# A change to a kernel

A Trainium2 kernel in Tile. Each change is traced through the code before it is run; then its result is given, and at the end why.

## The kernel

This version passes the check below.

~~~python
from contextlib import ExitStack
import concourse.bass as bass
import concourse.tile as tile
from concourse import mybir
from concourse.bass import ds, ts
from concourse._compat import with_exitstack
F32 = mybir.dt.float32
I32 = mybir.dt.int32
AF = mybir.ActivationFunctionType
ALU = mybir.AluOpType
PSUM = bass.MemoryType.PSUM
P = 128
D = 64
EPS = 1e-8
CH = 512
S = 32
CD = 2 * CH
LPB = 90
ROWS = 5
LAG = 9
XR = 8
IDX = 3
SIDES = (1, 3, 4, 5, 6, 7)
SOMETIMES = 5
EACH = 3
MOST = 1
LOAD = 24
SPLIT = 0.5
ROW = 4 * D
U8 = mybir.dt.uint8
@with_exitstack
def din_kernel(
    ctx: ExitStack,
    tc: tile.TileContext,
    r_user: bass.AP,
    r_hist: bass.AP,
    r_item: bass.AP,
    r_cate: bass.AP,
    u_emb: bass.AP,
    i_emb: bass.AP,
    c_emb: bass.AP,
    au_W1: bass.AP,
    au_b1: bass.AP,
    au_alpha: bass.AP,
    au_W2: bass.AP,
    au_b2: bass.AP,
    W1: bass.AP,
    b1: bass.AP,
    alpha1: bass.AP,
    W2: bass.AP,
    b2: bass.AP,
    alpha2: bass.AP,
    W3: bass.AP,
    b3: bass.AP,
    out: bass.AP,
):
    nc = tc.nc
    L, B = r_hist.shape
    NT = B // P
    TD = 2 * CD // P
    ND = NT // TD
    V = i_emb.shape[0]
    A = au_W1.shape[1]
    Z1, Z2, ZO = W1.shape[1], W2.shape[1], W3.shape[1]
    ZA = P // 2
    ZB = Z1 - ZA
    NS = len(SIDES)
    serial = iter(range(10**6))
    NC = NT - NS
    BODY = L - L % LPB if L > LPB else 0
    STATS = nc.vector.BN_STATS_DIM
    const = ctx.enter_context(tc.tile_pool(name="const", bufs=1))
    small = ctx.enter_context(tc.tile_pool(name="small", bufs=2))
    psum = ctx.enter_context(tc.tile_pool(name="psum", bufs=1, space=PSUM))
    def make(name, *shape, dt=F32):
        return const.tile(list(shape), dt, name=name)
    def col(v):
        return v.rearrange("(p o) -> p o", o=1)
    def quarter(e, g, n=S):
        return slice((2 * e + g) * S, (2 * e + g) * S + n)
    def column(c, n):
        if c in SIDES and n == TD - 1:
            return NC + SIDES.index(c)
        return c * TD + n - sum(s < c for s in SIDES)
    def columns(v):
        return v[: NC * P].rearrange("(p n) -> p n", n=NC)
    px = psum.tile([P, CD], F32, name="px")
    ph = psum.tile([P, CD], F32, name="ph")
    pg = psum.tile([P, CD], F32, name="pg")
    wb = psum.tile([P, CD], F32, name="wb")
    rows = [make(f"rows{i}", P, TD, D) for i in range(ROWS)]
    hT = [make(f"hT{i}", P, CD) for i in range(LAG)]
    xs = [make(f"xs{i}", P, CD) for i in range(XR)]
    itT = [make(f"itT{c}", P, CD) for c in range(ND)]
    curT = [make(f"curT{c}", P, CD) for c in range(ND)]
    hm = make("hm", P, CD)
    y = make("y", P, CD)
    ucT = [make(f"ucT{i}", P, CD) for i in range(4)]
    idx = [make(f"idx{i}", P, NC, dt=I32) for i in range(IDX)]
    ids = [make(f"ids{i}", P, NC, dt=I32) for i in range(2)]
    side = [make(f"side{i}", P, D) for i in range(3)]
    landed = [tc.alloc_semaphore(f"landed{i}") for i in range(3)]
    addrs = make("addrs", 2 * S + 1, NS * P, dt=I32)
    sidx = [make(f"sidx{i}", P, 1, dt=I32) for i in range(IDX)]
    addr = [addrs[i * S : i * S + 1] for i in range(3)]
    stats = [make(f"st{i}", P, 2 * ND, STATS) for i in range(3)]
    rstds = [make(f"rs{i}", P, 1) for i in range(3)]
    shifts = [make(f"sh{i}", P, 1) for i in range(3)]
    def gather(dst, ids, n, table):
        nc.gpsimd.indirect_dma_start(
            out=dst[:, n, :],
            out_offset=None,
            in_=table,
            in_offset=bass.IndirectOffsetOnAxis(ap=ids, axis=0),
        )
    def load_hist_ids(i, l):
        nc.sync.dma_start(
            idx[i], r_hist[ds(l, 1), : NC * P].rearrange("l (p n) -> p (l n)", n=NC)
        )
    def load_side_ids(i, l):
        j = column(SOMETIMES, TD - 1)
        nc.sync.dma_start(sidx[i], r_hist[ds(l, 1), j * P : (j + 1) * P].rearrange("l p -> p l"))
    def load_addresses(i, v):
        nc.sync.dma_start(addr[i], v[:, NC * P :])
    def scale_addresses(i):
        nc.vector.tensor_scalar_mul(addr[i], addr[i], ROW)
    def by_tile(t, i):
        return t[:, ts(i, CH)].rearrange("p (n t) -> p n t", t=S)
    def transpose(dst, of, n=slice(0, TD)):
        for i in range(2):
            for e in range(2):
                nc.vector.transpose(by_tile(dst[ts(e, D)], i)[:, n], of[ts(i, D), n, ts(e, S)])
    def layer(dst, pairs, first=True, last=True):
        for i in range(2):
            for j, (lhsT, rhs) in enumerate(pairs):
                nc.tensor.matmul(
                    dst[:, ts(i, CH)], lhsT, rhs[:, ts(i, CH)],
                    start=(first and j == 0), stop=(last and j == len(pairs) - 1),
                    skip_group_check=not (first and last),
                )
    def scale_and_shift(mean, var, rstd, shift):
        p, n = mean.shape
        v = small.tile([P, n], F32, tag=f"v{n}", name="v")
        h = small.tile([P, n], F32, tag=f"h{n}", name="h")
        v, h = v[:p], h[:p]
        guess = 0x5F375A00 - (1 << 22) + (1 << 30)
        nc.vector.tensor_scalar(v, var, EPS, -0.5, ALU.add, ALU.mult)
        nc.vector.tensor_single_scalar(h.bitcast(I32), v.bitcast(I32), 1, ALU.logical_shift_right)
        nc.vector.tensor_scalar(
            rstd.bitcast(I32), h.bitcast(I32), -1.0, float(guess), ALU.mult, ALU.add
        )
        for _ in range(3):
            if n == 1:
                nc.vector.scalar_tensor_tensor(h, rstd, v, rstd, ALU.mult, ALU.mult)
            else:
                nc.vector.tensor_mul(h, rstd, rstd)
                nc.vector.tensor_mul(h, h, v)
            nc.vector.scalar_tensor_tensor(rstd, h, 1.5, rstd, ALU.add, ALU.mult)
        nc.vector.scalar_tensor_tensor(shift, mean, -1.0, rstd, ALU.mult, ALU.mult)
    blk_h = make("blk_h", P, P)
    blk_i = make("blk_i", P, P)
    blk_m = make("blk_m", P, P)
    blk_p = make("blk_p", P, P)
    blk_x = make("blk_x", P, P)
    unit = make("unit", P, P)
    au_w = make("au_w", P, 4, A)
    au_bias = make("au_bias", P, 1)
    au_al = make("au_al", P, 1)
    au_1al = make("au_1al", P, 1)
    au_w2 = make("au_w2", P, 1)
    au_bias2 = make("au_bias2", P, 1)
    halves = [(0, S), (S, A - S)]
    def attention_weights():
        for t in (blk_h, blk_i, blk_m, blk_p, au_bias, au_al, au_w2):
            nc.vector.memset(t, 0.0)
        nc.sync.dma_start(au_bias2, au_b2.partition_broadcast(P))
        for e in range(2):
            w = au_W1.rearrange("(g d) a -> d g a", d=D)[e * S : (e + 1) * S]
            for g in range(2):
                r = quarter(e, g)
                nc.sync.dma_start(au_w[r], w)
                for q, (a0, n) in enumerate(halves):
                    c, a = quarter(q, g, n), slice(a0, a0 + n)
                    nc.vector.tensor_add(blk_h[r, c], au_w[r, 0, a], au_w[r, 2, a])
                    nc.vector.tensor_sub(blk_i[r, c], au_w[r, 1, a], au_w[r, 2, a])
                    nc.vector.tensor_copy(blk_m[r, c], au_w[r, 3, a])
                    nc.vector.memset(blk_p[r, quarter(q, g)], 1.0)
        for g in range(2):
            for q, (a0, n) in enumerate(halves):
                r, a = quarter(q, g, n), slice(a0, a0 + n)
                nc.sync.dma_start(au_bias[r], col(au_b1)[a])
                nc.sync.dma_start(au_al[r], col(au_alpha)[a])
                nc.sync.dma_start(au_w2[r], au_W2[a])
        nc.vector.tensor_scalar(au_1al, au_al, -1.0, 1.0, ALU.mult, ALU.add)
        nc.vector.tensor_mul(au_1al, au_1al, au_w2)
        nc.vector.tensor_mul(au_al, au_al, au_w2)
        nc.vector.tensor_scalar_mul(blk_x, blk_p, au_al)
        nc.vector.tensor_scalar_mul(blk_p, blk_p, au_1al)
        nc.vector.tensor_copy(unit, lanes)
        nc.vector.tensor_single_scalar(unit, unit, float(P), ALU.is_equal)
    w1a = make("w1a", P, 4, P)
    w1b = make("w1b", P, 4, S)
    w2a = make("w2a", P, P)
    w2b = make("w2b", P, P)
    w3 = make("w3", P, 4, P)
    b1a = make("b1a", P, 1)
    b1b = make("b1b", S, 1)
    bias2 = make("bias2", P, 1)
    res = [make(f"res{i}", P, 4, TD, ZO) for i in range(2)]
    bias3 = make("bias3", P, ZO)
    ala, alb, al2 = make("ala", P, 1), make("alb", P, 1), make("al2", P, 1)
    al1a, al1b, al12 = make("al1a", P, 1), make("al1b", P, 1), make("al12", P, 1)
    same_a = make("same_a", P, P)
    same_b = make("same_b", P, P)
    lanes, lane = (ucT[i][:, :P].bitcast(I32) for i in range(2))
    def head_weights():
        for t in (w1a, w1b, w2a, w2b, w3, bias2, al2):
            nc.vector.memset(t, 0.0)
        w1 = W1.rearrange("(f d) z -> d f z", d=D)
        for e in range(2):
            for g in range(2):
                r, d = quarter(e, g), ts(e, S)
                for f in (slice(0, 2), slice(3, 4)):
                    nc.sync.dma_start(w1a[r, f, ts(g, ZA)], w1[d, f, :ZA])
                    nc.sync.dma_start(w1b[r, f, ts(g, ZB)], w1[d, f, ZA:])
        for g in range(2):
            nc.sync.dma_start(w1a[ts(g, D), 2, ts(g, ZA)], w1[:, 2, :ZA])
            nc.sync.dma_start(w1b[ts(g, D), 2, ts(g, ZB)], w1[:, 2, ZA:])
            nc.sync.dma_start(w2a[ts(g, ZA), g * ZA : g * ZA + Z2], W2[:ZA])
            nc.sync.dma_start(b1a[ts(g, ZA)], col(b1)[:ZA])
            nc.sync.dma_start(ala[ts(g, ZA)], col(alpha1)[:ZA])
            nc.sync.dma_start(b1b[ts(g, ZB)], col(b1)[ZA:])
            nc.sync.dma_start(bias2[g * ZA : g * ZA + Z2], col(b2))
            nc.sync.dma_start(al2[g * ZA : g * ZA + Z2], col(alpha2))
            for j in range(4):
                r = slice(j * S + g * ZB, j * S + (g + 1) * ZB)
                nc.sync.dma_start(w2b[r, g * ZA : g * ZA + Z2], W2[ZA:])
                w = j * S + g * ZO
                nc.sync.dma_start(w3[g * ZA : g * ZA + Z2, j, w : w + ZO], W3)
                nc.sync.dma_start(alb[r], col(alpha1)[ZA:])
        nc.sync.dma_start(bias3, b3.partition_broadcast(P))
        for t, u in ((ala, al1a), (alb, al1b), (al2, al12)):
            nc.vector.tensor_scalar(u, t, -1.0, 1.0, ALU.mult, ALU.add)
        for t, n in ((same_a, ZA), (same_b, ZB)):
            nc.vector.tensor_single_scalar(lane, lanes, n - 1, ALU.bitwise_and)
            nc.vector.tensor_copy(t, lane)
            nc.vector.tensor_scalar(t, t, 0.0, n / P, ALU.is_equal, ALU.mult)
    keys = {}
    def tiles_by_address(l):
        round_, i = divmod(l, EACH)
        first = round_ * (EACH * (NS - 1) + MOST) + i * (NS - 1) + min(i, MOST)
        return first, [j for j, c in enumerate(SIDES) if has_side(l * ND + c)]
    queues = ((mybir.EngineType.SP, nc.sync), (mybir.EngineType.Activation, nc.scalar))
    def shares(n, s, split):
        many = round(n * split)
        runs = []
        for r0, end in ((s * n, s * n + many), (s * n + many, (s + 1) * n)):
            loads = -(-(end - r0) // LOAD)
            at = [r0 + (end - r0) * i // loads for i in range(loads + 1)]
            runs.append(list(zip(at, at[1:])))
        return runs
    def ask(queue, runs, first, tiles, at, table):
        engine, issue = queues[queue]
        flat = table.rearrange("v d -> (v d)").bitcast(U8)
        def place_of(r):
            return tiles[r // P] * P + r % P
        for r0, end in runs:
            while r0 < end:
                many = end - r0
                while place_of(r0 + many - 1) != place_of(r0) + many - 1:
                    many -= 1
                _, loaded = nc.values_load_multi_w_load_instructions(
                    at[:, place_of(r0) : place_of(r0) + many],
                    engines=(engine,), min_val=0, max_val=ROW * (table.shape[0] - 1),
                    skip_runtime_bounds_check_because="the DMA checks the address against the table",
                )
                for r, a in enumerate(loaded, r0):
                    m, p = first + r // P, r % P
                    key = keys.setdefault(m, f"rows{next(serial)}")
                    dma = issue.dma_start(
                        side[m % 3].bitcast(U8)[p : p + 1],
                        flat[ds(a, ROW)].rearrange("(o d) -> o d", o=1),
                    ).then_inc(landed[m % 3], 16)
                    tc.no_tile_sem_insts.add(dma.ins.name)
                    tc.add_to_no_dep_group(key, dma.ins)
                r0 += many
    def ask_hist(k, queue, some):
        l, s = divmod(k, ND)
        first, tiles = tiles_by_address(l)
        runs = shares(len(tiles) * P // ND, s, SPLIT)[queue]
        ask(queue, runs[some], first, tiles, addr[l % 3], i_emb)
    def ask_all(s, split, first, n, at, table):
        for queue, runs in enumerate(shares(NS * P // ND, s, split)):
            runs = [(r0, min(end, n * P)) for r0, end in runs if r0 < n * P]
            ask(queue, runs, first, range(n), at, table)
    def await_rows(m):
        if m in keys:
            fence = nc.vector.wait_ge(landed[m % 3], 16 * P)
            tc.declare_fence(fence.ins, group=keys.pop(m))
            nc.vector.sem_clear(landed[m % 3])
    def has_side(k):
        l, c = divmod(k, ND)
        return c in SIDES and (c != SOMETIMES or l % EACH < MOST)
    def fetch(k):
        l, c = divmod(k, ND)
        for n in range(TD - has_side(k)):
            j = column(c, n)
            ids = sidx[l % IDX] if j >= NC else idx[l % IDX][:, j : j + 1]
            gather(rows[k % ROWS], ids, n, i_emb)
    def gate(k):
        i = k // ND % 3
        nc.scalar.activation(pg, xs[k % XR], AF.Sigmoid, bias=shifts[i], scale=rstds[i])
    def weights(k):
        nc.vector.tensor_mul(y, pg, xs[k % XR])
        layer(wb, [(blk_x, xs[k % XR]), (blk_p, y)])
    def weigh(k):
        nc.vector.scalar_tensor_tensor(wb, wb, au_bias2, hT[k % LAG], ALU.add, ALU.mult)
        nc.vector.tensor_add(curT[k % ND], wb, curT[k % ND])
    def hidden(k):
        nc.scalar.activation(xs[k % XR], px, AF.Identity, bias=au_bias)
    def measure(k):
        l, c = divmod(k, ND)
        for i in range(2):
            nc.vector.bn_stats(stats[l % 3][:, 2 * c + i, :], xs[k % XR][:, ts(i, CH)])
    def place(k):
        if has_side(k):
            l, c = divmod(k, ND)
            first, tiles = tiles_by_address(l)
            place_tile(k, first + tiles.index(SIDES.index(c)))
    def place_tile(k, m):
        await_rows(m)
        nc.vector.tensor_copy(rows[k % ROWS][:, TD - 1], side[m % 3])
    def fetch_all(k, c, ids, table):
        for n in range(TD - (c in SIDES)):
            j = column(c, n)
            gather(rows[k % ROWS], ids[:, j : j + 1], n, table)
    def turn(k):
        transpose(hT[k % LAG], rows[k % ROWS])
        layer(ph, [(unit, hT[k % LAG])])
        layer(px, [(blk_h, hT[k % LAG]), (blk_i, itT[k % ND])], last=False)
    def product(k):
        nc.vector.tensor_mul(hm, ph, itT[k % ND])
        layer(px, [(blk_m, hm)], first=False)
    def moments(l):
        i = l % 3
        mv = small.tile([P, 2], F32, tag="mv", name="mv")
        nc.vector.bn_aggr(mv, stats[i].rearrange("p c s -> p (c s)"))
        other = small.tile([P, 2], F32, tag="other", name="other")
        for q in range(2):
            for g in range(2):
                nc.vector.tensor_copy(other[quarter(q, g)], mv[quarter(q, 1 - g)])
        total = small.tile([P, 2], F32, tag="total", name="total")
        nc.vector.tensor_add(total, mv, other)
        mean = small.tile([P, 1], F32, tag="mean", name="mean")
        nc.vector.tensor_scalar_mul(mean, total[:, 0:1], 0.5)
        dev = small.tile([P, 1], F32, tag="dev", name="dev")
        nc.vector.tensor_sub(dev, mv[:, 0:1], mean)
        half = small.tile([P, 1], F32, tag="half", name="half")
        nc.vector.tensor_scalar_mul(half, total[:, 1:2], 0.5)
        var = small.tile([P, 1], F32, tag="var", name="var")
        nc.vector.scalar_tensor_tensor(var, dev, dev, half, ALU.mult, ALU.add)
        scale_and_shift(mean, var, rstds[i], shifts[i])
    def step(k, last=None, weighed=()):
        def has(j):
            return last is None or j <= last
        ends = (k - 2) % ND == ND - 1
        if has(k):
            fetch(k)
        if has(k - 2):
            hidden(k - 2)
            if ends:
                measure(k - 2)
                moments((k - 2) // ND)
        if has(k):
            ask_hist(k, 0, slice(None))
            ask_hist(k, 1, slice(0, 1))
        if k - LAG not in weighed:
            gate(k - LAG)
        if has(k):
            ask_hist(k, 1, slice(1, None))
        if has(k - 1):
            place(k - 1)
            turn(k - 1)
        if has(k - 2) and not ends:
            measure(k - 2)
        if has(k - 1):
            product(k - 1)
        if k - LAG not in weighed:
            weights(k - LAG)
            weigh(k - LAG)
    def steps(l0, n, end, then=None):
        for k in range(n * ND):
            l, c = divmod(k, ND)
            if c == 0 and l + 1 < end:
                load_hist_ids((l + 1) % IDX, l0 + l + 1)
                if (l + 1) % EACH >= MOST:
                    load_side_ids((l + 1) % IDX, l0 + l + 1)
            if c == 2 and (l + 1 < end or then is not None):
                load_addresses((l + 1) % 3, r_hist[ds(l0 + l + 1, 1)] if l + 1 < end else then)
            if c == 4 and (l + 1 < end or then is not None):
                scale_addresses((l + 1) % 3)
            step(k)
    V_C = c_emb.shape[0]
    NB = -(-V_C // P)
    PB = V_C // NB
    assert NB * PB == V_C
    HALVES = 2 * ND
    SPREAD = 6
    dram = ctx.enter_context(tc.tile_pool(name="dram", bufs=1, space=bass.MemoryType.DRAM))
    cs = [dram.tile([P, TD], I32, name=f"cs{c}") for c in range(ND)]
    catT = [dram.tile([P, CD], F32, name=f"catT{c}") for c in range(ND)]
    values = make("values", P, NB)
    table = curT[0][:PB, : NB * D].rearrange("p (b d) -> p b d", d=D)
    spread = [t[:PB].bitcast(I32) for t in hT[:SPREAD]]
    stages = [t[:, ts(i, CH)] for t in (y, ucT[2]) for i in range(2)]
    bank = [t[:, ts(i, CH)] for t in (px, ph, pg, wb) for i in range(2)]
    def order_categories():
        for c in range(ND):
            n, j = TD - (c in SIDES), column(c, 0)
            nc.scalar.dma_start(cs[c][:, :n], columns(r_cate)[:, j : j + n])
            if c in SIDES:
                j = column(c, TD - 1)
                nc.scalar.dma_start(cs[c][:, n:], col(r_cate[j * P : (j + 1) * P]))
        nc.scalar.dma_start(table, c_emb.rearrange("(b p) d -> p b d", p=PB))
    def spread_categories(q):
        c, i = divmod(q, 2)
        half = cs[c][ts(i, D)].rearrange("p n -> (p n)")
        nc.scalar.dma_start(spread[q % SPREAD], half.partition_broadcast(PB))
    def pick_categories(q):
        for b in range(NB):
            ones = xs[(q * NB + b) % XR][:PB]
            nc.vector.tensor_scalar(
                ones, spread[q % SPREAD], values[:PB, b : b + 1], None, ALU.is_equal
            )
            for g in range(2):
                nc.tensor.matmul(
                    bank[q % 8][ts(g, D)], table[:, b], ones[:, ts(g, CH)],
                    start=b == 0, stop=b == NB - 1, skip_group_check=True,
                )
        nc.scalar.copy(
            stages[q % 4].rearrange("p (n t) -> p n t", t=S),
            bank[q % 8].rearrange("p (t n) -> p n t", n=TD),
        )
    def store_categories(q):
        c, i = divmod(q, 2)
        nc.scalar.dma_start(catT[c][:, ts(i, CH)], stages[q % 4])
    with tc.manual_schedule():
        nc.sync.dma_start(ids[0], columns(r_item))
        load_addresses(2, r_item.rearrange("(o b) -> o b", o=1))
        nc.vector.memset(hm, 0.0)
        nc.scalar.copy(hT[SPREAD], hm)
        order_categories()
        load_hist_ids(0, 0)
        load_addresses(0, r_hist[0:1])
        nc.sync.dma_start(ids[1], columns(r_user))
        nc.gpsimd.iota(lanes, pattern=[[1, P]], base=P, channel_multiplier=-1)
        for q in range(SPREAD - 1):
            spread_categories(q)
        for b in range(NB):
            nc.vector.tensor_scalar(
                values[:, b : b + 1], lanes[:, 0:1], -1.0, float(P + b * PB), ALU.mult, ALU.add
            )
        scale_addresses(2)
        for t in (*hT[SPREAD + 1 :], *curT[1:]):
            nc.scalar.copy(t, hm)
        for c in range(ND + 1):
            if c < ND:
                fetch_all(c, c, ids[0], i_emb)
                ask_all(c, 0.56, -NS, NS, addr[2], i_emb)
                for q in (2 * c, 2 * c + 1):
                    pick_categories(q)
                    if q + SPREAD - 1 < HALVES:
                        spread_categories(q + SPREAD - 1)
                    if q:
                        store_categories(q - 1)
            if c == 0:
                attention_weights()
                scale_addresses(0)
            if c:
                if c - 1 in SIDES:
                    place_tile(c - 1, SIDES.index(c - 1) - NS)
                transpose(itT[c - 1], rows[(c - 1) % ROWS])
        store_categories(HALVES - 1)
        layer(px, [(blk_m, hm)])
        for t in xs:
            nc.scalar.copy(t, hm)
        for t in (*hT[:SPREAD], *side, curT[0], rows[-1 % ROWS]):
            nc.vector.memset(t, 0.0)
        for i in range(3):
            nc.vector.memset(rstds[i], 0.0)
            nc.vector.memset(shifts[i], 0.0)
        nc.vector.bn_stats(stats[-1 % 3][:, 0, :], hm[:, :CH])
        for c in range(1, 2 * ND):
            nc.vector.tensor_copy(stats[-1 % 3][:, c, :], stats[-1 % 3][:, 0, :])
        head_weights()
    if BODY:
        with tc.For_i(0, BODY, LPB) as l0:
            with tc.manual_schedule():
                steps(l0, LPB, LPB + 1)
                await_rows(tiles_by_address(LPB)[0] - 1)
    K = (L - BODY) * ND
    za = [hT[(K - LAG + c) % LAG] for c in range(ND)]
    zb = [xs[(K - XR + j) % XR] for j in range(2)]
    zst = [make(f"zst{i}", P, n, STATS) for i, n in enumerate((2 * ND, 4, 2 * ND))]
    def measure_head(i, j, t, h):
        nc.vector.bn_stats(zst[i][:, 2 * j + h, :], t[:, ts(h, CH)])
    sums = {}
    def leading(t, j, n):
        return t.rearrange("p (j c) -> p j c", c=CH)[:, j : j + n, 0]
    def start_moments(key, j, n, i, same):
        if j == 0:
            sums[key] = small.tile([P, n, 2], F32, tag=f"hmv{key}", name="hmv")
        mv = sums[key]
        nc.vector.bn_aggr(mv[:, j], zst[i].rearrange("p c s -> p (c s)"))
        nc.tensor.matmul(leading(pg, j, 1), same, mv[:, j, 0:1], start=True, stop=True)
    def end_moments(key, sames):
        n = len(sames)
        mv = sums[key]
        mean = leading(pg, 0, n)
        dev = small.tile([P, n], F32, tag=f"hdev{key}", name="hdev")
        nc.vector.tensor_sub(dev, mv[:, :, 0], mean)
        if n == 1:
            nc.vector.scalar_tensor_tensor(dev, dev, dev, mv[:, :, 1], ALU.mult, ALU.add)
        else:
            nc.vector.tensor_mul(dev, dev, dev)
            nc.vector.tensor_add(dev, dev, mv[:, :, 1])
        for j, same in enumerate(sames):
            nc.tensor.matmul(leading(wb, j, 1), same, dev[:, j : j + 1], start=True, stop=True)
        rstd = small.tile([P, n], F32, tag=f"hrstd{key}", name="hrstd")
        shift = small.tile([P, n], F32, tag=f"hshift{key}", name="hshift")
        scale_and_shift(mean, leading(wb, 0, n), rstd, shift)
        return [(rstd[:, j : j + 1], shift[:, j : j + 1]) for j in range(n)]
    user, category = ucT[:2], ucT[2:]
    def head_layer(pairs):
        layer(px, [(w1a[:, f], t) for f, t in pairs], last=False)
        layer(ph[:S], [(w1b[:, f], t) for f, t in pairs], last=False)
    def evacuate(dst, src, bias, i, j):
        for h in range(2):
            nc.scalar.activation(dst[:, ts(h, CH)], src[:, ts(h, CH)], AF.Identity, bias=bias)
            measure_head(i, j, dst, h)
    def head_units(c):
        evacuate(za[c], px, b1a, 0, c)
        if c == ND - 1:
            start_moments("z", 0, 2, 0, same_a)
        for h in range(2):
            nc.scalar.activation(
                zb[c // 4][ts(c % 4, S), ts(h, CH)], ph[:S, ts(h, CH)], AF.Identity, bias=b1b
            )
            if c % 4 == 3:
                measure_head(1, c // 4, zb[c // 4], h)
    with tc.manual_schedule():
        steps(BODY, L - BODY, L - BODY, r_user.rearrange("(o b) -> o b", o=1))
        U = addr[(L - BODY) % 3]
        j = column(SIDES[-1], TD - 1)
        nc.sync.dma_start(sidx[0], col(r_user[j * P : (j + 1) * P]))
        first = -(-tiles_by_address(L - BODY)[0] // 3) * 3
        weighed = {*range(-LAG, K - LAG), K, K + 1}
        for j in range(ND + 2):
            if j < ND:
                fetch_all(K + j, j, ids[1], u_emb)
                if j == SIDES[-1]:
                    gather(rows[(K + j) % ROWS], sidx[0], TD - 1, u_emb)
                nc.sync.dma_start(category[j % 2], catT[j])
            step(K + j, K - 1, weighed)
            weighed.add(K + j - LAG)
            left = [k for k in range(K) if k not in weighed]
            if j >= 2 and left:
                gate(left[0])
                weights(left[0])
                weigh(left[0])
                weighed.add(left[0])
            if j < ND:
                ask_all(j, SPLIT, first, NS - 1, U, u_emb)
            if 1 <= j <= ND:
                c = j - 1
                head_layer(((2, category[c % 2]), (1, itT[c]), (3, curT[c])))
                if c in SIDES[:-1]:
                    place_tile(K + c, first + SIDES.index(c))
                parts = (0, TD) if c < ND - 1 else (0, TD - 4, TD)
                for n in map(slice, parts, parts[1:]):
                    transpose(user[c % 2], rows[(K + c) % ROWS], n)
                    for dst, w in ((px, w1a[:, 0]), (ph[:S], w1b[:, 0])):
                        for i in range(2):
                            nc.tensor.matmul(
                                by_tile(dst, i)[:, n], w, by_tile(user[c % 2], i)[:, n],
                                start=False, stop=n.stop == TD, skip_group_check=True,
                            )
                head_units(c)
        temps = [y, hm, ucT[2], ucT[3]]
        turns = iter(range(1000))
        def dice(dst, z, norm, al1, al, parts=1, scalar=False):
            p = temps[next(turns) % len(temps)]
            for i in range(parts):
                c = ts(i, CD // parts)
                nc.scalar.activation(p[:, c], z[:, c], AF.Sigmoid, bias=norm[1], scale=norm[0])
                if scalar:
                    nc.scalar.activation(p[:, c], p[:, c], AF.Identity, bias=al, scale=al1)
                else:
                    nc.vector.tensor_scalar(p[:, c], p[:, c], al1, al, ALU.mult, ALU.add)
                nc.vector.tensor_mul(dst[:, c], p[:, c], z[:, c])
        pz = [px, ph, pg, wb]
        z2 = itT
        start_moments("z", 1, 2, 1, same_b)
        na, nb = end_moments("z", (same_a, same_b))
        ab = ucT[:2]
        beside = {0: range(4), 4: range(4, 6), 6: range(6, 8)}
        for c in range(ND + 2):
            if c < ND:
                if c % 4 == 0:
                    dice(ab[c // 4], zb[c // 4], nb, al1b, alb, 2 if c == 0 else 1, c > 0)
                for i in range(2):
                    for k in beside.get(c, ()):
                        r = ts(k % 4, S)
                        nc.tensor.matmul(
                            pz[k % 4][:, ts(i, CH)], w2b[r], ab[k // 4][r, ts(i, CH)],
                            start=True, stop=False, skip_group_check=True,
                        )
                dice(curT[c], za[c], na, al1a, ala, 2 if c == 0 else 1, c % 2 == 1)
                layer(pz[c % 4], [(w2a, curT[c])], first=False)
            if c >= 2:
                evacuate(z2[c - 2], pz[(c - 2) % 4], bias2, 2, c - 2)
        start_moments("z2", 0, 1, 2, same_a)
        (n2,) = end_moments("z2", (same_a,))
        def finish(g):
            t = xs[(K - 1 - g) % XR]
            r = t.rearrange("p (i n m) -> p i n m", i=2, m=S)
            for i in range(2):
                nc.vector.transpose(t[:, ts(i, CH)], pz[2 * g][:, ts(i, CH)])
                nc.vector.tensor_add(
                    res[g][:, 2 * i : 2 * i + 2],
                    r[:, i, :, : 2 * ZO].rearrange("p n (g o) -> p g n o", o=ZO),
                    bias3.unsqueeze(1).unsqueeze(1).to_broadcast([P, 2, TD, ZO]),
                )
        def send(g, queues):
            for q in range(4):
                c = 4 * g + q
                n, j = TD - (c in SIDES), column(c, 0)
                of = res[g][ts(q, S)]
                queues[0].dma_start(
                    out[: NC * P].rearrange("(b t n) o -> t b n o", t=S, n=NC)[:, :, j : j + n],
                    of[:, :, :n],
                )
                if c in SIDES:
                    j = column(c, TD - 1)
                    queues[1].dma_start(
                        out[j * P : (j + 1) * P].rearrange("(b t) o -> t b o", t=S), of[:, :, n]
                    )
        for c in range(ND):
            g, q = divmod(c, 4)
            dice(curT[c], z2[c], n2, al12, al2, 2 if c == 0 else 1, c % 2 == 1)
            layer(pz[2 * g], [(w3[:, q], curT[c])], first=q == 0, last=q == 3)
        finish(0)
        send(0, (nc.sync, nc.scalar))
        finish(1)
        send(1, (nc.sync, nc.scalar))
_INS = ["r_user", "r_hist", "r_item", "r_cate"] + [
    "L0_rec_" + n
    for n in (
        "u_emb i_emb c_emb au_W1 au_b1 au_alpha au_W2 au_b2 W1 b1 alpha1 W2 b2 alpha2 W3 b3".split()
    )
]
def kernel(**inputs):
    import numpy as np
    from concourse import bacc
    from concourse.bass_utils import run_bass_kernel_spmd
    nc = bacc.Bacc("TRN2", target_bir_lowering=False, num_devices=1)
    arrays, args = {}, []
    for name in _INS:
        a = np.ascontiguousarray(inputs[name])
        arrays[f"in_{name}"] = a
        args.append(
            nc.dram_tensor(f"in_{name}", a.shape, mybir.dt.from_np(a.dtype), kind="ExternalInput").ap()
        )
    shape = (inputs["r_user"].shape[0], inputs["L0_rec_W3"].shape[1])
    args.append(nc.dram_tensor("out_0", shape, F32, kind="ExternalOutput").ap())
    with tile.TileContext(nc) as tc:
        din_kernel(tc, *args)
    r = run_bass_kernel_spmd(nc, [arrays], core_ids=[0])
    return r.results[0]["out_0"]
~~~

## The check

Each version is built for the chip and then run in the instruction-level simulator with its race detector on. The run must end, and the outputs must be finite and agree with the reference within bounds. A version can fail by a data race, a semaphore race, a deadlock, NaN or inf, wrong values, a read of memory that it has not written, or a refusal by the build. The simulator fills memory that was never written with NaN and refuses most reads of bytes that still belong to an earlier tile. Tile gives a tile its slot at its first write; tiles of one tag take their slots in the order in which the code first writes them, while other ready work may be reordered; a deadlock over slots is found when the kernel is built.

## Change 1, to the kernel above

~~~diff
--- before.py
+++ after.py
@@ -98,6 +98,7 @@
     ucT = [make(f"ucT{i}", P, CD) for i in range(4)]
     idx = [make(f"idx{i}", P, NC, dt=I32) for i in range(IDX)]
     ids = [make(f"ids{i}", P, NC, dt=I32) for i in range(2)]
+    side_ids = [make(f"side_ids{i}", P, NS, dt=I32) for i in range(2)]
     side = [make(f"side{i}", P, D) for i in range(3)]
     landed = [tc.alloc_semaphore(f"landed{i}") for i in range(3)]
     addrs = make("addrs", 2 * S + 1, NS * P, dt=I32)
@@ -204,7 +205,7 @@
     w2b = make("w2b", P, P)
     w3 = make("w3", P, 4, P)
     b1a = make("b1a", P, 1)
-    b1b = make("b1b", S, 1)
+    b1b = make("b1b", P, 1)
     bias2 = make("bias2", P, 1)
     res = [make(f"res{i}", P, 4, TD, ZO) for i in range(2)]
     bias3 = make("bias3", P, ZO)
@@ -229,7 +230,6 @@
             nc.sync.dma_start(w2a[ts(g, ZA), g * ZA : g * ZA + Z2], W2[:ZA])
             nc.sync.dma_start(b1a[ts(g, ZA)], col(b1)[:ZA])
             nc.sync.dma_start(ala[ts(g, ZA)], col(alpha1)[:ZA])
-            nc.sync.dma_start(b1b[ts(g, ZB)], col(b1)[ZA:])
             nc.sync.dma_start(bias2[g * ZA : g * ZA + Z2], col(b2))
             nc.sync.dma_start(al2[g * ZA : g * ZA + Z2], col(alpha2))
             for j in range(4):
@@ -238,6 +238,7 @@
                 w = j * S + g * ZO
                 nc.sync.dma_start(w3[g * ZA : g * ZA + Z2, j, w : w + ZO], W3)
                 nc.sync.dma_start(alb[r], col(alpha1)[ZA:])
+                nc.sync.dma_start(b1b[r], col(b1)[ZA:])
         nc.sync.dma_start(bias3, b3.partition_broadcast(P))
         for t, u in ((ala, al1a), (alb, al1b), (al2, al12)):
             nc.vector.tensor_scalar(u, t, -1.0, 1.0, ALU.mult, ALU.add)
@@ -289,10 +290,6 @@
         first, tiles = tiles_by_address(l)
         runs = shares(len(tiles) * P // ND, s, SPLIT)[queue]
         ask(queue, runs[some], first, tiles, addr[l % 3], i_emb)
-    def ask_all(s, split, first, n, at, table):
-        for queue, runs in enumerate(shares(NS * P // ND, s, split)):
-            runs = [(r0, min(end, n * P)) for r0, end in runs if r0 < n * P]
-            ask(queue, runs, first, range(n), at, table)
     def await_rows(m):
         if m in keys:
             fence = nc.vector.wait_ge(landed[m % 3], 16 * P)
@@ -330,10 +327,16 @@
     def place_tile(k, m):
         await_rows(m)
         nc.vector.tensor_copy(rows[k % ROWS][:, TD - 1], side[m % 3])
-    def fetch_all(k, c, ids, table):
-        for n in range(TD - (c in SIDES)):
+    def load_all_ids(i, v):
+        for s in range(NS):
+            j = NC + s
+            nc.sync.dma_start(side_ids[i][:, s : s + 1], col(v[j * P : (j + 1) * P]))
+    def fetch_all(k, c, i, table, by_address=()):
+        for n in range(TD):
             j = column(c, n)
-            gather(rows[k % ROWS], ids[:, j : j + 1], n, table)
+            at = ids[i][:, j : j + 1] if j < NC else side_ids[i][:, j - NC : j - NC + 1]
+            if j - NC not in by_address:
+                gather(rows[k % ROWS], at, n, table)
     def turn(k):
         transpose(hT[k % LAG], rows[k % ROWS])
         layer(ph, [(unit, hT[k % LAG])])
@@ -414,14 +417,12 @@
     spread = [t[:PB].bitcast(I32) for t in hT[:SPREAD]]
     stages = [t[:, ts(i, CH)] for t in (y, ucT[2]) for i in range(2)]
     bank = [t[:, ts(i, CH)] for t in (px, ph, pg, wb) for i in range(2)]
-    def order_categories():
-        for c in range(ND):
-            n, j = TD - (c in SIDES), column(c, 0)
-            nc.scalar.dma_start(cs[c][:, :n], columns(r_cate)[:, j : j + n])
-            if c in SIDES:
-                j = column(c, TD - 1)
-                nc.scalar.dma_start(cs[c][:, n:], col(r_cate[j * P : (j + 1) * P]))
-        nc.scalar.dma_start(table, c_emb.rearrange("(b p) d -> p b d", p=PB))
+    def order_categories(c):
+        n, j = TD - (c in SIDES), column(c, 0)
+        nc.scalar.dma_start(cs[c][:, :n], columns(r_cate)[:, j : j + n])
+        if c in SIDES:
+            j = column(c, TD - 1)
+            nc.scalar.dma_start(cs[c][:, n:], col(r_cate[j * P : (j + 1) * P]))
     def spread_categories(q):
         c, i = divmod(q, 2)
         half = cs[c][ts(i, D)].rearrange("p n -> (p n)")
@@ -446,27 +447,26 @@
         nc.scalar.dma_start(catT[c][:, ts(i, CH)], stages[q % 4])
     with tc.manual_schedule():
         nc.sync.dma_start(ids[0], columns(r_item))
-        load_addresses(2, r_item.rearrange("(o b) -> o b", o=1))
+        load_all_ids(0, r_item)
         nc.vector.memset(hm, 0.0)
         nc.scalar.copy(hT[SPREAD], hm)
-        order_categories()
-        load_hist_ids(0, 0)
-        load_addresses(0, r_hist[0:1])
-        nc.sync.dma_start(ids[1], columns(r_user))
         nc.gpsimd.iota(lanes, pattern=[[1, P]], base=P, channel_multiplier=-1)
-        for q in range(SPREAD - 1):
-            spread_categories(q)
+        for c in range(3):
+            order_categories(c)
+        nc.scalar.dma_start(table, c_emb.rearrange("(b p) d -> p b d", p=PB))
+        for c in range(3, ND):
+            if c - 3 < SPREAD - 1:
+                spread_categories(c - 3)
+            order_categories(c)
         for b in range(NB):
             nc.vector.tensor_scalar(
                 values[:, b : b + 1], lanes[:, 0:1], -1.0, float(P + b * PB), ALU.mult, ALU.add
             )
-        scale_addresses(2)
         for t in (*hT[SPREAD + 1 :], *curT[1:]):
             nc.scalar.copy(t, hm)
         for c in range(ND + 1):
             if c < ND:
-                fetch_all(c, c, ids[0], i_emb)
-                ask_all(c, 0.56, -NS, NS, addr[2], i_emb)
+                fetch_all(c, c, 0, i_emb)
                 for q in (2 * c, 2 * c + 1):
                     pick_categories(q)
                     if q + SPREAD - 1 < HALVES:
@@ -475,10 +475,14 @@
                         store_categories(q - 1)
             if c == 0:
                 attention_weights()
+                load_hist_ids(0, 0)
+                load_addresses(0, r_hist[0:1])
                 scale_addresses(0)
+            if c == 2:
+                nc.sync.dma_start(ids[1], columns(r_user))
+                load_all_ids(1, r_user)
+                head_weights()
             if c:
-                if c - 1 in SIDES:
-                    place_tile(c - 1, SIDES.index(c - 1) - NS)
                 transpose(itT[c - 1], rows[(c - 1) % ROWS])
         store_categories(HALVES - 1)
         layer(px, [(blk_m, hm)])
@@ -492,7 +496,6 @@
         nc.vector.bn_stats(stats[-1 % 3][:, 0, :], hm[:, :CH])
         for c in range(1, 2 * ND):
             nc.vector.tensor_copy(stats[-1 % 3][:, c, :], stats[-1 % 3][:, 0, :])
-        head_weights()
     if BODY:
         with tc.For_i(0, BODY, LPB) as l0:
             with tc.manual_schedule():
@@ -501,9 +504,12 @@
     K = (L - BODY) * ND
     za = [hT[(K - LAG + c) % LAG] for c in range(ND)]
     zb = [xs[(K - XR + j) % XR] for j in range(2)]
-    zst = [make(f"zst{i}", P, n, STATS) for i, n in enumerate((2 * ND, 4, 2 * ND))]
+    zst = [make(f"zst{i}", P, n, STATS) for i, n in enumerate((2 * ND, ND, 2 * ND))]
+    QH = CH // 2
     def measure_head(i, j, t, h):
         nc.vector.bn_stats(zst[i][:, 2 * j + h, :], t[:, ts(h, CH)])
+    def others(c):
+        return zb[c // 4][:, ts(c % 4, QH)]
     sums = {}
     def leading(t, j, n):
         return t.rearrange("p (j c) -> p j c", c=CH)[:, j : j + n, 0]
@@ -531,9 +537,24 @@
         scale_and_shift(mean, leading(wb, 0, n), rstd, shift)
         return [(rstd[:, j : j + 1], shift[:, j : j + 1]) for j in range(n)]
     user, category = ucT[:2], ucT[2:]
-    def head_layer(pairs):
-        layer(px, [(w1a[:, f], t) for f, t in pairs], last=False)
-        layer(ph[:S], [(w1b[:, f], t) for f, t in pairs], last=False)
+    def head_layer(pairs, first=False, last=False, n=(0, TD)):
+        for i in range(2):
+            for j, (f, t) in enumerate(pairs):
+                nc.tensor.matmul(
+                    by_tile(px, i)[:, slice(*n)], w1a[:, f], by_tile(t, i)[:, slice(*n)],
+                    start=first and j == 0, stop=last, skip_group_check=True,
+                )
+        for j, (f, t) in enumerate(pairs):
+            for r in range(4):
+                n0 = r % 2 * TD // 2
+                of = slice(max(n[0], n0), min(n[1], n0 + TD // 2))
+                if of.start < of.stop:
+                    to = slice(of.start - n0, of.stop - n0)
+                    nc.tensor.matmul(
+                        ph[ts(r, S), :QH].rearrange("p (n t) -> p n t", t=S)[:, to],
+                        w1b[:, f], by_tile(t, r // 2)[:, of],
+                        start=first and j == 0, stop=last, skip_group_check=True,
+                    )
     def evacuate(dst, src, bias, i, j):
         for h in range(2):
             nc.scalar.activation(dst[:, ts(h, CH)], src[:, ts(h, CH)], AF.Identity, bias=bias)
@@ -542,49 +563,40 @@
         evacuate(za[c], px, b1a, 0, c)
         if c == ND - 1:
             start_moments("z", 0, 2, 0, same_a)
-        for h in range(2):
-            nc.scalar.activation(
-                zb[c // 4][ts(c % 4, S), ts(h, CH)], ph[:S, ts(h, CH)], AF.Identity, bias=b1b
-            )
-            if c % 4 == 3:
-                measure_head(1, c // 4, zb[c // 4], h)
+        nc.scalar.activation(others(c), ph[:, :QH], AF.Identity, bias=b1b)
+        nc.vector.bn_stats(zst[1][:, c, :], others(c))
     with tc.manual_schedule():
         steps(BODY, L - BODY, L - BODY, r_user.rearrange("(o b) -> o b", o=1))
         U = addr[(L - BODY) % 3]
-        j = column(SIDES[-1], TD - 1)
-        nc.sync.dma_start(sidx[0], col(r_user[j * P : (j + 1) * P]))
         first = -(-tiles_by_address(L - BODY)[0] // 3) * 3
+        tiles = [SIDES.index(c) for c in (3, 5)]
         weighed = {*range(-LAG, K - LAG), K, K + 1}
-        for j in range(ND + 2):
+        for j in range(ND + 1):
+            c = j - 1
             if j < ND:
-                fetch_all(K + j, j, ids[1], u_emb)
-                if j == SIDES[-1]:
-                    gather(rows[(K + j) % ROWS], sidx[0], TD - 1, u_emb)
+                fetch_all(K + j, j, 1, u_emb, tiles)
                 nc.sync.dma_start(category[j % 2], catT[j])
             step(K + j, K - 1, weighed)
             weighed.add(K + j - LAG)
+            runs = [(r0, r0 + LOAD) for r0 in (2 * LOAD * j, 2 * LOAD * j + LOAD)]
+            runs = [(r0, min(end, len(tiles) * P)) for r0, end in runs if r0 < len(tiles) * P]
+            ask(0, runs, first, tiles, U, u_emb)
+            if j:
+                head_layer(((2, category[c % 2]), (1, itT[c])), first=True)
             left = [k for k in range(K) if k not in weighed]
             if j >= 2 and left:
                 gate(left[0])
                 weights(left[0])
                 weigh(left[0])
                 weighed.add(left[0])
-            if j < ND:
-                ask_all(j, SPLIT, first, NS - 1, U, u_emb)
-            if 1 <= j <= ND:
-                c = j - 1
-                head_layer(((2, category[c % 2]), (1, itT[c]), (3, curT[c])))
-                if c in SIDES[:-1]:
-                    place_tile(K + c, first + SIDES.index(c))
+            if j:
+                head_layer(((3, curT[c]),))
+                if c in SIDES and SIDES.index(c) in tiles:
+                    place_tile(K + c, first + tiles.index(SIDES.index(c)))
                 parts = (0, TD) if c < ND - 1 else (0, TD - 4, TD)
-                for n in map(slice, parts, parts[1:]):
-                    transpose(user[c % 2], rows[(K + c) % ROWS], n)
-                    for dst, w in ((px, w1a[:, 0]), (ph[:S], w1b[:, 0])):
-                        for i in range(2):
-                            nc.tensor.matmul(
-                                by_tile(dst, i)[:, n], w, by_tile(user[c % 2], i)[:, n],
-                                start=False, stop=n.stop == TD, skip_group_check=True,
-                            )
+                for n in zip(parts, parts[1:]):
+                    transpose(user[c % 2], rows[(K + c) % ROWS], slice(*n))
+                    head_layer(((0, user[c % 2]),), last=n[1] == TD, n=n)
                 head_units(c)
         temps = [y, hm, ucT[2], ucT[3]]
         turns = iter(range(1000))
@@ -603,20 +615,23 @@
         start_moments("z", 1, 2, 1, same_b)
         na, nb = end_moments("z", (same_a, same_b))
         ab = ucT[:2]
-        beside = {0: range(4), 4: range(4, 6), 6: range(6, 8)}
         for c in range(ND + 2):
             if c < ND:
                 if c % 4 == 0:
                     dice(ab[c // 4], zb[c // 4], nb, al1b, alb, 2 if c == 0 else 1, c > 0)
-                for i in range(2):
-                    for k in beside.get(c, ()):
-                        r = ts(k % 4, S)
+                dice(curT[c], za[c], na, al1a, ala, 2 if c == 0 else 1, c % 2 == 1)
+                for h in range(2):
+                    for r in (h, h + 2):
                         nc.tensor.matmul(
-                            pz[k % 4][:, ts(i, CH)], w2b[r], ab[k // 4][r, ts(i, CH)],
+                            pz[c % 4][:, ts(r, QH)], w2b[ts(r, S)],
+                            ab[c // 4][ts(r, S), ts(c % 4, QH)],
                             start=True, stop=False, skip_group_check=True,
                         )
-                dice(curT[c], za[c], na, al1a, ala, 2 if c == 0 else 1, c % 2 == 1)
-                layer(pz[c % 4], [(w2a, curT[c])], first=False)
+                    for r in (h, h + 2):
+                        nc.tensor.matmul(
+                            pz[c % 4][:, ts(r, QH)], w2a, curT[c][:, ts(r, QH)],
+                            start=False, stop=True, skip_group_check=True,
+                        )
             if c >= 2:
                 evacuate(z2[c - 2], pz[(c - 2) % 4], bias2, 2, c - 2)
         start_moments("z2", 0, 1, 2, same_a)
~~~

### Trace

1. Hunks in order.
- `side_ids`: two new SBUF tiles [128, 6] I32.
- `b1b` grows to [128, 1], loaded through `r` in the `j` loop.
- `ask_all` removed; `load_all_ids` new; `fetch_all` gathers side columns from `side_ids` unless in `by_address`.
- `order_categories` per `c`; prologue reordered; `head_weights()` moves into trip `c == 2`; prologue `place_tile` removed.
- `zst[1]` becomes [128, 8, STATS]; `others(c)` is a 256-column slice of `zb`.
- `head_layer` gets `start=first`, writes `px` and `ph[ts(r, S), :QH]`.
- Tail loop runs `ND + 1` trips; tiles [1, 3] come by address on queue 0.
- Second layer: four `w2b` and four `w2a` matmuls of 256 columns into `pz[c % 4]`.

2. Sizes. TD = 16; `SIDES` up to 7 and `pz[2 * g]` with g of 0, 1 give ND = 8, NT = 128, NC = 122. `ts(g, ZB)` twice into S = 32 columns gives ZB = 16. PSUM tiles are [128, 1024] fp32, two banks each. SBUF growth is 64 bytes for `side_ids` and four more stats rows. L is not printed.

3. `side_ids`. Column s is loaded from `v[(122+s)*128 : ...]`; s = 5 ends at 16384 = B. `column(c, 15)` for a side is NC + index, so `at` is that column. `load_all_ids(0, ...)` precedes trip 0 and `load_all_ids(1, ...)` sits in trip 2, both ahead of their gathers, as tracked DMAs. For j < NC, `j - NC` is negative and never in `tiles`.

4. `b1b`. r = j*32 + g*16, 16 rows, j 0..3, g 0..1: all 128 partitions are written, and partition j*32 + g*16 + z matches column g*16 + z of `w1b` in quadrant j.

5. Prologue order. Spreads 0..4 read `cs[0], cs[0], cs[1], cs[1], cs[2]`, ordered in `range(3)` before them. Does the moved `head_weights` still find `lanes`? `lanes` is `ucT[0]`, written by the iota and not overwritten in the prologue; `lane` is `ucT[1]`; `stages` use `y` and `ucT[2]`. No overlap. `addr[2]` loses its early load, but `load_addresses((l+1) % 3, ...)` at c == 2 and the scale at c == 4 of l = 1 come before `ask_hist` of l = 2. The `memset` of `side` formerly followed the fences; now no by-address DMA precedes it. The first history round starts with `landed` at 0 and empty `keys`.

6. Tail asks. 256 rows, 48 a trip: j = 0: 0..48; j = 1: ..96; j = 2: ..144, finishing tile `first` (row 127) and starting `first+1`; j = 5: 240..256; (264) is filtered. `place_of` maps rows to tiles 1 and 3; the run 120..144 is cut at 128 by the `while`. `place_tile` for c = 3 (j = 4) waits on `first`, c = 5 (j = 6) on `first+1`; each has 128 DMAs, 16*128 = 2048, all emitted before the wait. Is the last history tile placed before its `side` slot is reused? History tile of k = K-1 is placed by `place(k-1)` in `step(K)`, j = 0, before the first ask. `first` is rounded up to a multiple of 3, so slot 0 was last used by one of the final three tiles. The DMA into `side[0]` follows the tracked `tensor_copy` read that follows the `sem_clear` on VectorE. That order rests on Tile keeping the write-after-read edge on these DMAs, whose handling under `no_tile_sem_insts` is not printed. Slot 1 is first asked at j = 2.

7. `px`/`ph` against the last history steps. `step(K)`: `turn(K-1)`, `product(K-1)` write `px`, `ph`. `step(K+1)`: `hidden(K-1)` reads `px`; `head_layer(first=True)` follows at j = 1. Tile orders it after that read.

8. `px` group. For bank i, j == 0 has `start=True` over the full 512 columns and 128 partitions; later matmuls add. The user parts (0,12), (12,16) add on disjoint columns. One start per bank per c.

9. `ph` group. Output `ph[32r:32r+32, :256]`, all in bank 0 of `ph`, lhsT `w1b[:, f]` with K = 128, M = 32: column tiles, not row tiles. The Trainium skill, "PSUM — Partial Sum Buffer", states that a first matmul clears the bits of its bank on the quadrants it writes only, and that different column tiles may share a bank. The four starts therefore leave each other alone. Columns: r = 0 takes half 0, n 0..8; r = 1 half 0, n 8..16; r = 2, 3 half 1, so quadrant r holds columns r*256..+256. For n = (12,16): r even gives of = 12..8, skipped; r odd of = 12..16, to = 4..8. For (0,12): r odd of = 8..12, to = 0..4. All covered; quadrants 0 and 2 get no `stop` at c = 7, and the same page says the last flag has no effect. r = 3 starts at partition 96, a listed tile position.

10. `zb` reuse. `zb[0] = xs[K % 8]` = `xs[0]` (k = K-8), `zb[1]` = k = K-7. `others(0)` is written at the end of j = 1; `step(K+1)` gates and weighs k = K-8 first. K-7 is weighed in `step(K+2)`; `zb[1]` is written at j = 5. Weighing: j = 2 extra K-6; j = 3 step takes K-6 as done, extra K-5; ... j = 7 extra K-1. `step(K+8)` has k-LAG = K-1, done. `curT[c]` needs k = K-8+c: c = 1 at j = 2 has K-7; c = 7 at j = 8 has K-1. `za[c]` overwrites `hT` of K-9+c, weighed earlier. The dropped trip j = 9 had K in `weighed` and did nothing. Statistics: eight chunks of 256 equal counts per partition, `same_b` averages partitions equal modulo 16.

11. Second layer, bits. Column blocks r = 0, 1 lie in bank 0, r = 2, 3 in bank 1. h = 0: start r = 0 (bank 0), r = 2 (bank 1), then `w2a` adds on both. h = 1: start r = 1 clears bank 0's bits, with block 0 already complete and its data kept; then `w2a` adds on block 1. Values match: `ab[c//4][ts(r,S), ts(c%4,QH)]` is quadrant r, columns r*256 of chunk c.

12. Second layer, row tiles. `w2b[ts(r, S)]` are 32-row tiles. The PSUM page warns that two row tiles must not write one bank together, and Tile gives TensorE pairs queue order only. Concurrent neighbours r = 0, 2 and r = 1, 3 write different banks. Bank 0 is written by row tile 0 and then row tile 1, with two full-array `w2a` matmuls between, which use every row group; "TensorE: Matmul & The Clock Gate" states that matmuls start and end in program order. No semaphore lies between them. Whether the detector counts the full-array matmuls as separation is not printed; `for r in (h, h + 2)` keeps same-bank row tiles non-adjacent. `pz[c % 4]` is rewritten at c+4, after `evacuate` at c+2.

13. Weighing. No certain fault was found. The riskiest new access is row tile 1 writing bank 0 of `pz` after row tile 0, closed by the intervening `w2a` matmuls over `for r in (h, h + 2)`; next comes the `side[0]` reuse at j = 0, closed by `step(K + j, ...)` preceding `ask`. A bank conflict remains possible, but the version is expected to pass.

Verdict before the run: it passes the check (chance of passing: 66 in 100).

### Result

The version failed with a data race.

~~~text
PsumBankConflict: PSUM bank conflict (core 0): PE WRITE(px_64) and the earlier PE WRITE(px_64) both use PSUM bank 0, partitions 0-31, and nothing orders them: the earlier instruction is PE instruction #19703 and engine PE is only synchronized with PE instructions through #19702. PSUM collision: two Tensor Engine matmuls from different row tiles (stationary operands at SBUF partitions 0 and 32, tiling mode 32x128) write the same PSUM bank quadrant (partitions 0-127 and 0-127) without ordering. The PE array runs different row tiles of one tiling mode concurrently; on trn2 this is NRT error 1004 (PSUM_COLLISION) at 4 or more fp32 columns per matmul and silently wrong sums at 1-2 columns.
Prior Instruction I-298859 :  PE Matmult wait:S[DVE_49]>=12101 out=[dt.float32@px_64_set:[[1024, 128], [1, 256]]] in=[dt.float32@ucT0_108_set:[[1024, 32], [1, 256]], dt.float32@w2b_150_set:[[128, 32], [1, 128]]] start_tensor_calc=True stop_tensor_calc=False tile_size=(32, 128) tile_position=(0, 0) 
Current Instruction I-298863 :  PE Matmult out=[dt.float32@px_64_set+256:[[1024, 128], [1, 256]]] in=[dt.float32@ucT0_108_set+32768:[[1024, 32], [1, 256]], dt.float32@w2b_150_set+4096:[[128, 32], [1, 128]]] start_tensor_calc=True stop_tensor_calc=False tile_size=(32, 128) tile_position=(32, 0) 
~~~

## Trying a fix

Step 12 of the trace names this pair: `w2b[ts(r, S)]` at partitions 0 and 32 write columns 0..255 and 256..511 of `px`, bank 0. The intervening `w2a` matmuls give no synchronization, as #19703 against #19702 shows. Full-height stationaries remove the row tiles without extra waits or banks.

~~~diff
--- before.py
+++ after.py
@@ -203,5 +203,5 @@
     w1b = make("w1b", P, 4, S)
     w2a = make("w2a", P, P)
-    w2b = make("w2b", P, P)
+    w2b = make("w2b", P, 4, P)
     w3 = make("w3", P, 4, P)
     b1a = make("b1a", P, 1)
@@ -235,5 +235,5 @@
             for j in range(4):
                 r = slice(j * S + g * ZB, j * S + (g + 1) * ZB)
-                nc.sync.dma_start(w2b[r, g * ZA : g * ZA + Z2], W2[ZA:])
+                nc.sync.dma_start(w2b[r, j, g * ZA : g * ZA + Z2], W2[ZA:])
                 w = j * S + g * ZO
                 nc.sync.dma_start(w3[g * ZA : g * ZA + Z2, j, w : w + ZO], W3)
@@ -624,6 +624,6 @@
                     for r in (h, h + 2):
                         nc.tensor.matmul(
-                            pz[c % 4][:, ts(r, QH)], w2b[ts(r, S)],
-                            ab[c // 4][ts(r, S), ts(c % 4, QH)],
+                            pz[c % 4][:, ts(r, QH)], w2b[:, r],
+                            ab[c // 4][:, ts(c % 4, QH)],
                             start=True, stop=False, skip_group_check=True,
                         )
~~~

Every second-layer matmul now contracts 128 partitions, so no two row tiles meet in a bank. `w2b[:, r]` is zero outside quadrant r, by the existing `memset`, and `ab` is written on all partitions, so the sums stay equal. The tile grows by 1536 bytes per partition, which should fit beside roughly 200 KiB already used. The remaining risk is a fault in the last layers that this early stop hid. Chance of passing: 86 in 100.

The patched version passed the check.

The run confirms that the reported conflict is gone and that the check finds no second fault behind it; the patched version was not run on a chip. The patch cures the fault: the `w2b` matmuls are no longer row tiles, and the quadrant split of `ph` and `zb` stays. It gives up the possible overlap of r = 0 with 2 and of r = 1 with 3, and 1536 bytes per partition.

## Why change 1 failed

The deciding rule is in the message and in the Trainium skill, "PSUM — Partial Sum Buffer": different row tiles may not use one bank at the same time, and software must synchronize them. Queue order does not count. Before the change each row tile had its own `pz[k % 4]`, so a bank met one row tile only.

The skill measures error 1004 for overlapping row tiles. Whether two full-array matmuls in between keep them apart on a chip was not run.

The trace in hindsight. Step 12 named the exact pair, "Bank 0 is written by row tile 0 and then row tile 1", and noted "No semaphore lies between them." It then leaned on matmuls that "start and end in program order", and step 13 called the access "closed by the intervening `w2a` matmuls". Order of starts and ends does not mean that an earlier matmul has finished when a later one starts; the TensorE page shows row tiles overlapping under that same order. The printed code showed the gap: r = 1 reads `ab[c // 4]`, already awaited for r = 0, and `w2b`, loaded before the barriers of `tc.For_i`, so r = 1 needs no new wait, and the `w2a` matmuls between need at most a wait for their own operands such as `curT[c]`, not for an earlier matmul. With the rule step 12 itself cited, the forecast should have been that the version fails. The counts in steps 2, 6, 9 and 10 hold on recount; the `side[0]` reuse runs before the second layer, drew no report before this stop, and is unchanged in the patched version, which passed.

To carry over. When a change lets two row tiles of one tiling mode write the same quadrant of one PSUM bank, look for a wait or an explicit drain between them, or a shared row tile. Queue order and other matmuls in between do not satisfy the check.
